# A change to a kernel

A Trainium2 kernel in raw Bass. Each change is traced through the code before it is run; then its result is given, and at the end why.

## The inputs

The reference program's inputs, by name, type and shape:

~~~text
x: float32 [32, 56, 128]
ctx_1024: float32 [32, 1500, 128]
L0_attn_w_qkv: float32 [128, 384]
L0_attn_proj_matrix: float32 [16, 8, 32]
L0_attn_w_out: float32 [128, 128]
L0_attn_b_out: float32 [128]
L0_xattn_Wq: float32 [128, 128]
L0_xattn_bq: float32 [128]
L0_xattn_Wk: float32 [128, 128]
L0_xattn_bk: float32 [128]
L0_xattn_Wv: float32 [128, 128]
L0_xattn_bv: float32 [128]
L0_xattn_Wo: float32 [128, 128]
L0_xattn_bo: float32 [128]
L0_ffn_W1: float32 [128, 512]
L0_ffn_b1: float32 [512]
L0_ffn_quantum_phases: float32 [512]
L0_ffn_quantum_weights_real: float32 [512]
L0_ffn_quantum_weights_imag: float32 [512]
L0_ffn_W2: float32 [512, 128]
L0_ffn_b2: float32 [128]
~~~

## The kernel

This version passes the check below. Parts that the changes do not touch are left out, as marked.

~~~python
from contextlib import ExitStack
import numpy as np
import concourse.bass as bass
from concourse import mybir
F32 = mybir.dt.float32
F16 = mybir.dt.float16
ALU = mybir.AluOpType
ACT = mybir.ActivationFunctionType
AX = mybir.AxisListType
P = 128
B, N, D = 32, 56, 128
S = 1500
# ... lines 13 to 16 left out
QUADS = B // 8
# ... lines 18 to 20 left out
HQ = H * N
KP = 125
KT = S // KP
KC = 3
CH = S // KC
MB = HQ // P
NM = MB * KC
# ... lines 28 to 30 left out
RING = 3
# ... lines 32 to 42 left out
for _name, _w in (("ident", P), ("wqT", P), ("wkT", P), ("wv", P), ("proj", H * FEAT), ("w_out", P),
# ... lines 44 to 46 left out
                  ("bk", 1), ("bv", 1), ("b1", 4), ("theta", 4), ("wr", 4), ("wi", 4)):
# ... lines 48 to 51 left out
def wait_past(engine, semaphore, count):
    if not isinstance(count, int) or count > 0:
        engine.wait_ge(semaphore, count)
def settle(engine, counter):
    engine.nop().then_inc(counter, 1)
STORE_ORDER = (0, 1, 3, 2)
END_SLOT = 2
X2T_STEPS = (2, 4, 6)
FBUF = 4
# ... lines 61 to 90 stand in the diff
    order = [("K", c) for c in range(KC)] + [("V", c) for c in range(KC)] + [("M", j) for j in range(NM)]
    return 2 + (order + [("X", 0)]).index((kind, i)) % 4
# ... lines 93 to 95 left out
        def w(name):
            at, width = PACK[name]
            return pack[:, at:at + width]
# ... lines 99 to 111 left out
def ln_stats(dve, src, stats, mv, sems, q):
    stats_done, var_ready, settled = sems
    for p in range(4):
        last = dve.bn_stats(stats[:, p, :], src[:, p * D:(p + 1) * D])
    last.then_inc(stats_done, 1)
    dve.wait_ge(stats_done, q + 1)
    settle(dve, settled)
    for p in range(4):
        last = dve.bn_aggr(mv[:, p, :], stats[:, p, :])
    last.then_inc(var_ready, 1)
def ln_apply(dve, src, dst, mv, std, rstd, std_ready, rstd_ready, q):
# ... lines 123 to 125 left out
    for p in range(4):
        last = dve.tensor_scalar(dst[:, p * D:(p + 1) * D], src[:, p * D:(p + 1) * D],
                                 mv[:, p, 0:1], rstd[:, p:p + 1], ALU.subtract, ALU.mult)
    return last
def decoder_block(nc, ctx_dram, x_dram, pack_dram, out_dram, m):
    pack, w, ident, eps, b2_all, wslots = (m[k] for k in ("pack", "w", "ident", "eps", "b2_all", "wslots"))
# ... lines 132 to 138 stand in the diff
        def sem(name):
            return stack.enter_context(nc.semaphore(name))
        wqp, wkp = sb("wqp", [P, H * FEAT]), sb("wkp", [P, H * FEAT])
        WkH, WkL = sb("WkH", [P, P], F16), sb("WkL", [P, P], F16)
        WvH, WvL = sb("WvH", [P, P], F16), sb("WvL", [P, P], F16)
# ... lines 144 to 161 left out
        qh = sb("qh", [P, B * SLOT], F16)
        ql = sb("ql", [P, B * SLOT], F16)
        q_stack = sb("q_stack", [96, G, B * SLOT], F16)
# ... lines 165 to 184 left out
        sp_settled, pool_settled, dve_settled = sem("sp_settled"), sem("pool_settled"), sem("dve_settled")
        mask_kv = w("maskKV").rearrange("p (e a c) -> p e a c", e=1, a=1).to_broadcast([P, 2, 8, 32])
# ... lines 187 to 193 stand in the diff
        v_ext = [sb(f"v_ext{i}", [P, KT, G, 48]) for i in range(2)]
        probs = sb("probs", [P, PBUF, HQ])
        mx = sb("mx", [P, NM])
        mrow = sb("mrow", [P, MB])
        m16, mT = sb("m16", [P, MB], F16), sb("mT", [MB, P], F16)
        ident16 = sb("ident16", [P, P], F16)
# ... lines 200 to 203 left out
        ready = {k: sem(f"unit_{k}") for k in "KVMXRY"}
        kh_done, kl_done, v_done, mx_done = sem("kh_done"), sem("kl_done"), sem("v_done"), sem("mx_done")
        m_fold, m_cast, m_ready, m_placed = sem("m_fold"), sem("m_cast"), sem("m_ready"), sem("m_placed")
        qd_ready, qm_ready, k_stacked = sem("qd_ready"), sem("qm_ready"), sem("k_stacked")
        s_ready, p_ready, pv_done = sem("s_ready"), sem("p_ready"), sem("pv_done")
        o_copied, r_inv, o_ready, y_added = sem("o_copied"), sem("r_inv"), sem("o_ready"), sem("y_added")
# ... lines 210 to 220 left out
        ln_stats_done, ln_var, ln_std, ln_rstd = ([sem(f"ln{k}_{what}") for k in (2, 3)]
# ... lines 222 to 228 left out
        UNITS = QUADS * G
        LAST = QUADS - 1
# ... lines 231 to 242 stand in the diff
                sp.dma_start(pack[:, 0:PACK_FIRST], pack_dram[:, 0:PACK_FIRST]).then_inc(pack_first, 16)
                sp.wait_ge(x_zeroed, 1)
                for e in range(2):
                    sp.dma_start(x_pairs[SLOT * e:SLOT * e + N, 0:4, :], x_view[e, :, 0:4, :]
                                 ).then_inc(x_first, 16)
                sp.dma_start(pack[:, PACK_FIRST:], pack_dram[:, PACK_FIRST:]).then_inc(pack_rest, 16)
                for e in range(2):
                    sp.dma_start(x_pairs[SLOT * e:SLOT * e + N, 4:, :], x_view[e, :, 4:, :]
                                 ).then_inc(x_rest, 16)
                def load(n, buf):
                    src = ctx_dram[bass.ds(n, 1), :, :].rearrange("o d s -> d (o s)")
                    sp.dma_start(c_in[:, buf, :], src).then_inc(c_loaded[buf], 16)
                load(0, 0)
                load(1, 1)
                def stack_q(q):
                    sp.wait_ge(ql_done, q + 1)
                    settle(sp, sp_settled)
                    wait_past(sp, q_stacked, q * 192)
                    if not isinstance(q, int):
                        settle(sp, sp_settled)
                    for c, part in enumerate((qh, ql, qh)):
                        for g in range(G):
                            sp.dma_start(q_stack[32 * c:32 * c + 32, g, bass.ds(q * QT, QT)],
                                         part[32 * g:32 * g + 32, bass.ds(q * QT, QT)]).then_inc(q_stacked, 16)
                stack_q(0)
                with sp.Fori(1, QUADS - 1) as q:
                    stack_q(q)
# ... lines 270 to 276 stand in the diff
                def place_m(n, u):
                    sp.wait_ge(m_ready, n + 1)
                    settle(sp, sp_settled)
                    sp.dma_start(q_diag[u][96:97, :].rearrange("o (r c) -> o r c", c=P), mT[:, :]).then_inc(m_placed, 16)
                sp.wait_ge(init, INIT)
                stack_k(0, 0)
                load(2, 0)
                sp.wait_ge(c_split, 2)
# ... lines 285 to 287 left out
                def body(b, u, stage2, load4):
                    if load4:
                        sp.wait_ge(c_split, b + 3)
                        settle(sp, sp_settled)
                        load(b + 4, u)
                    if stage2:
                        wait_past(sp, s_ready, b * KT)
                        settle(sp, sp_settled)
                        stack_k(b + 1, 1 - u)
                        place_m(b + 1, 1 - u)
                for b in range(2):
                    body(b, b, True, True)
                with sp.Fori(1, (B - 4) // 2) as i:
                    for u in range(2):
                        body(i * 2 + u, u, True, True)
                for b in range(B - 4, B):
                    body(b, b % 2, b + 1 < B, b + 4 < B)
                for count, q in enumerate(STORE_ORDER):
                    sp.wait_ge(out_ready, count + 1)
                    for e in range(2):
                        sp.dma_start(out_view[q, e, :, :, :],
                                     x_all[SLOT * e:SLOT * e + N, q, :].rearrange("r (p d) -> r p d", p=4)
                                     ).then_inc(stored, 16)
                sp.wait_ge(stored, QUADS * 32)
            @block.gpsimd
            def _(pool):
# ... lines 314 to 328 left out
                def add_b_out(q):
# ... lines 330 to 334 left out
                    nc.gpsimd.tensor_tensor(
                        xres[:, :].rearrange("p (a d) -> p a d", a=4), x_quad(q).rearrange("p (a d) -> p a d", a=4),
                        b_all[:, :].rearrange("p (o d) -> p o d", o=1).to_broadcast([P, 4, D]),
                        ALU.add).then_inc(xres_ready, 1)
# ... lines 339 to 344 left out
                def split(n, buf, half):
                    pool.wait_ge(c_loaded[buf], half * 16 + 16)
                    settle(pool, pool_settled)
                    nc.gpsimd.tensor_copy(c_hl[:, buf, 0, 0:S], c_in[:, buf, :]).then_inc(c_hi, 1)
                    pool.wait_ge(c_hi, n + 1)
                    nc.gpsimd.tensor_tensor(c_hl[:, buf, 1, 0:S], c_in[:, buf, :], c_hl[:, buf, 0, 0:S],
                                            ALU.subtract).then_inc(c_split, 1)
# ... lines 352 to 382 left out
                pool.wait_ge(ready["V"], KC)
                split(2, 0, 1)
                pool.wait_ge(q_stacked, 192 * QUADS)
                def body(b, pair, u, s1, s2, s3):
                    if s2:
                        wait_past(pool, s_ready, b * KT)
                        settle(pool, pool_settled)
                        diag_q(b + 1, 1 - u)
                    if s1:
                        pool.wait_ge(ready["M"], (b + 1) * NM)
                        settle(pool, pool_settled)
                        max_q(b + 2, u)
                    if s3:
                        pool.wait_ge(ready["V"], b * KC + 2 * KC)
                        split(b + 3, 1 - u, pair + 1 + u)
# ... lines 398 to 404 left out
                def add_b2(q):
                    pool.wait_ge(x2T_ps, q + 1)
                    xs = x_all[:, q, :].rearrange("p (a d) -> p a d", a=4)
                    nc.gpsimd.tensor_tensor(xs, xs, b2_all[:, :].rearrange("p (o d) -> p o d", o=1
                                                                           ).to_broadcast([P, 4, D]),
                                            ALU.add).then_inc(x2b_done, 1)
                for q in range(LAST):
                    add_b2(q)
                for k in range(UNITS):
                    pool.wait_ge(whole_ready, k + 1)
                    nc.gpsimd.tensor_tensor(turns[:, k % FBUF, :], turns[:, k % FBUF, :], whole[:, k % FBUF, :],
                                            ALU.subtract).then_inc(frac_ready, 1)
                add_b2(LAST)
            @block.scalar
            def _(act):
# ... lines 420 to 447 left out
                def denominators(q):
                    act.wait_ge(at_ps, q + 1)
                    nc.scalar.activation(den[:, :], banks[7], ACT.Identity, bias=eps_z[:, 0:1]).then_inc(den_done, 1)
# ... lines 451 to 456 left out
                def q_hi(q):
                    act.wait_ge(q_ps, q + 1)
                    nc.scalar.activation(qh[:, bass.ds(q * QT, QT)], banks[1], ACT.Identity,
                                         bias=w("bq")).then_inc(qh_done, 1)
                def exp(b, t):
                    act.wait_ge(s_ready, b * KT + t + 1)
                    wait_past(act, pv_done, b * KT + t - PBUF + 1)
                    nc.scalar.activation(probs[0:KP, t % PBUF, :].rearrange("p (a c) -> p a c", a=2),
                                         scores[t % 2][0:KP, :, 0:2 * GC], ACT.Exp, scale=SCALE).then_inc(p_ready, 1)
                def v_copy(n, i, u, bank):
                    act.wait_ge(ready["V"], n * 3 + i + 1)
                    nc.scalar.copy(v_ext[u][0:KP, 4 * i:4 * i + 4, :, 8:40],
                                   bank[0:KP, :].rearrange("p (t j c) -> p t j c", t=4, j=G)).then_inc(v_done, 1)
                def m_copy(n, bank):
# ... lines 471 to 482 stand in the diff
                with act.Fori(1, QUADS - 1) as q:
                    front(q, True, True)
# ... lines 485 to 494 stand in the diff
                act.wait_ge(turns_in, 1)
                nc.scalar.activation(ang[:, 3:5, :], ang[:, 1:3, :], ACT.Sin, scale=TWO_PI_BELOW).then_inc(sin_done, 1)
                root(QUADS - 1)
                x1_T(QUADS - 1)
# ... lines 499 to 519 stand in the diff
                                         bias=eps[:, 0:1]).then_inc(ln_std[k], 1)
                def x2_T(q):
# ... lines 522 to 528 stand in the diff
                body(B - 2, 0, False, True)
                root_f(0, 0, 4 * LAST, 1)
                body(B - 1, 1, False, False)
                def turn(k):
                    act.wait_ge(h_ps, k + 1)
                    nc.scalar.activation(turns[:, k % FBUF, :], banks[k % G], ACT.Identity,
# ... lines 535 to 537 left out
                for k in range(UNITS):
# ... lines 539 to 544 left out
                    if k == ROOT_UNIT:
                        root_f(0, 4 * LAST, 4 * QUADS, 2)
                    if k == ROOT_UNIT + 2:
                        x2_T(LAST)
                root_f(1, 0, 4 * LAST, LAST)
                root_f(1, 4 * LAST, 4 * QUADS, QUADS)
            @block.tensor
            def _(pe):
                pe.wait_ge(pack_first, 16)
                for i, name in enumerate(("wqT", "wkT")):
# ... lines 555 to 643 left out
                def unit(kind, i, n, u, bank, before):
                    if before is not None:
                        held, j, k = before
                        pe.wait_ge(DONE[held], k * PER[held] + j + 1)
                    if kind == "K":
                        if i == 0:
                            pe.wait_ge(c_split, n + 1)
                        for k, (wt, part) in enumerate(((WkH, 0), (WkH, 1), (WkL, 0))):
                            last = nc.tensor.matmul(bank[:, 0:CH], wt[:, :], c_hl[:, u, part, i * CH:(i + 1) * CH],
                                                    start=(k == 0), stop=(k == 2))
                    elif kind == "V":
                        for j in range(4):
                            at = (4 * i + j) * KP
# ... lines 657 to 669 stand in the diff
                    elif kind == "R":
                        pe.wait_ge(o_copied, n + 1)
                        nc.tensor.matmul(bank[:, 0:3 * N], w("selA"), o_sb[:, u, 0:3 * N], start=True, stop=True)
                        last = nc.tensor.matmul(bank[:, 3 * N:GC], w("selB"), o_sb[:, u, 3 * N:GC], start=True,
                                                stop=True)
                    else:
                        pe.wait_ge(o_ready, n * 2 + 2)
# ... lines 677 to 683 stand in the diff
                        pe.wait_ge(qd_ready, b + 1)
                        pe.wait_ge(m_placed, (b + 1) * 16)
                    wait_past(pe, p_ready, b * KT + t - 1)
# ... lines 687 to 691 left out
                def pv(b, t, u):
                    if t == 0:
                        pe.wait_ge(v_done, b * 3 + 3)
                        wait_past(pe, o_copied, b)
                    pe.wait_ge(p_ready, b * KT + t + 1)
                    for j in range(G):
                        at = j * GC
                        nc.tensor.matmul(O[32 * j:32 * j + 32, 0:3 * N], v_ext[u][0:KP, t, j, 0:32],
                                         probs[0:KP, t % PBUF, at:at + 3 * N], start=(t == 0), stop=(t == KT - 1),
                                         skip_group_check=True)
                    for j in range(G):
                        at = j * GC
                        last = nc.tensor.matmul(O[32 * j:32 * j + 16, 3 * N:GC], v_ext[u][0:KP, t, j, 32:48],
# ... lines 705 to 737 stand in the diff
                    for p in range(4):
                        last = nc.tensor.transpose(X2T_BANK[:, p * P:(p + 1) * P], x_all[:, q, p * D:(p + 1) * D],
                                                   ident)
                    last.then_inc(x2T_ps, 1)
                def hidden(k):
                    q, g = divmod(k, G)
# ... lines 744 to 748 left out
                def project(k):
                    q, g = divmod(k, G)
# ... lines 751 to 757 left out
                    if g == G - 1:
                        last.then_inc(f_ps, 1)
# ... lines 760 to 767 stand in the diff
                pe.wait_ge(pack_rest, 16)
                pe.wait_ge(split_done, 2)
# ... lines 770 to 772 left out
                early("K", 0, [0])
                queries(QUADS - 2)
                early("K", 0, range(1, KC))
                early("V", 0, range(KC))
                early("M", 0, range(0, 4))
                attend(QUADS - 1)
                early("M", 0, range(4, 8))
                out_projection(QUADS - 1)
                early("M", 0, range(8, 16))
                x1_T(QUADS - 1)
                early("M", 0, range(16, 19))
                queries(QUADS - 1)
                early("M", 0, range(19, NM))
                early("X", 0, [0])
                early("K1", 1, range(KC))
# ... lines 788 to 800 stand in the diff
                        unit("R", 0, B - 1, 1, ring[END_SLOT], None)
                        unit("Y", 0, B // 2 - 1, 0, ring[END_SLOT], None)
                    if k == ROOT_UNIT + 5:
                        x2_T(LAST)
# ... lines 805 to 809 left out
            def _(dve):
# ... lines 811 to 819 left out
                dve.memset(c_hl[:, :, :, S:S + 4], 0.0).then_inc(c_zeroed, 1)
                def feature(q, u):
# ... lines 822 to 827 left out
                    dve.scalar_tensor_tensor(dst, e_buf[:, u % 4, :], 1.0, relu_buf[:, u % 4, :], ALU.min,
                                             ALU.add).then_inc(feat_done, 1)
                def residual(q):
                    dve.wait_ge(yo_ps, q + 1)
                    dve.wait_ge(xres_ready, q + 1)
                    dve.tensor_tensor(xr[:, :], banks[1], xres[:, :], ALU.add).then_inc(xr_done, 1)
# ... lines 834 to 846 left out
                def q_lo(q):
                    dve.wait_ge(qh_done, q + 1)
                    dve.scalar_tensor_tensor(ql[:, bass.ds(q * QT, QT)], banks[1], w("bq"),
                                             qh[:, bass.ds(q * QT, QT)], ALU.add, ALU.subtract).then_inc(ql_done, 1)
# ... lines 851 to 877 left out
                for name, hi, lo in (("WkT", WkH, WkL), ("WvT", WvH, WvL)):
                    dve.tensor_tensor(lo[:, :], w(name), hi[:, :], ALU.subtract).then_inc(split_done, 1)
                for t in k_stack:
                    dve.memset(t[0:96, :, S:S + 4], 0.0).then_inc(init, 1)
                dve.memset(o_n[:, :, :, :], 0.0).then_inc(init, 1)
                steps = [0]
                def chain(ins):
                    ins.then_inc(c_step, 1)
                    steps[0] += 1
                    dve.wait_ge(c_step, steps[0])
# ... lines 888 to 890 left out
                chain(dve.tensor_scalar(n, n, ROUND, -ROUND, ALU.add, ALU.add))
                chain(dve.scalar_tensor_tensor(theta_r[:, :], n, -C1, theta, ALU.mult, ALU.add))
                chain(dve.scalar_tensor_tensor(theta_r[:, :], n, -C2, theta_r[:, :], ALU.mult, ALU.add))
                chain(dve.scalar_tensor_tensor(theta_r[:, :], n, -C3, theta_r[:, :], ALU.mult, ALU.add))
                chain(dve.tensor_scalar(f0, theta_r[:, :], INV2PI, None, ALU.mult))
                chain(dve.scalar_tensor_tensor(u_bias[:, :], w("b1"), 0.1 * INV2PI, f0, ALU.mult, ALU.add))
                chain(dve.tensor_scalar(f0, f0, 0.5, -0.5, ALU.min, ALU.max))
                chain(dve.tensor_scalar(f1, f0, 0.25, None, ALU.add))
                chain(dve.tensor_scalar(n, f1, ROUND, -ROUND, ALU.add, ALU.add))
                dve.tensor_tensor(f1, f1, n, ALU.subtract).then_inc(turns_in, 1)
                front(1, True)
# ... lines 902 to 918 stand in the diff
                                      ALU.max).then_inc(m_fold, 1)
                    dve.wait_ge(m_fold, n + 1)
                    wait_past(dve, ready["X"], n)
                    dve.tensor_scalar(m16[:, 0:MB], mrow[:, :], -1.0 / SHIFT, None, ALU.mult).then_inc(m_cast, 1)
                def invert(b, u, bank):
                    dve.wait_ge(ready["R"], b + 1)
                    dve.reciprocal(r_sb[:, u, :], bank[:, 0:GC]).then_inc(r_inv, 1)
                def scale_o(b, u):
                    dve.wait_ge(r_inv, b + 1)
                    dve.tensor_tensor(o_n[:, :, u, 0:N], o_sb[:, u, :].rearrange("p (s n) -> p s n", s=4),
                                      r_sb[:, u, :].rearrange("p (s n) -> p s n", s=4), ALU.mult).then_inc(o_ready, 1)
                def add_y(pair, bank):
                    dve.wait_ge(ready["Y"], pair + 1)
                    xs = x_pairs[:, bass.ds(pair, 1), :].rearrange("p o d -> p (o d)")
                    dve.tensor_tensor(xs, bank[:, 0:D], xs, ALU.add).then_inc(y_added, 1)
                def o_copy(b, u):
# ... lines 935 to 944 stand in the diff
                    m_max(0, i, banks[early_bank("M", i)])
                    if i == 3:
# ... lines 947 to 950 left out
                    if i == 12:
                        normalise(QUADS - 1)
# ... lines 953 to 959 stand in the diff
                chain(dve.tensor_tensor(ang[:, 5, :], ang[:, 5, :], ang[:, 6, :], ALU.add))
                chain(dve.scalar_tensor_tensor(s_coef[:, :], ang[:, 5, :], 0.1, w("wi"), ALU.mult, ALU.mult))
                def stats_of(k, pairs):
                    for a in pairs:
                        last = dve.bn_stats(stats_f[:, a, :], x_pairs[:, a, :])
                    last.then_inc(ln_stats_done[k], 1)
                def variances(k, pairs, count):
                    dve.wait_ge(ln_stats_done[k], count)
                    for a in pairs:
                        last = dve.bn_aggr(mv_f[:, k, a, :], stats_f[:, a, :])
                    last.then_inc(ln_var[k], 1)
                def invert_std(k, pairs, count):
                    dve.wait_ge(ln_std[k], count)
                    dve.reciprocal(rstd_f[:, k, pairs[0]:pairs[-1] + 1], std_f[:, k, pairs[0]:pairs[-1] + 1]
                                   ).then_inc(ln_rstd[k], 1)
                    dve.wait_ge(ln_rstd[k], count)
                def normalised(k, q):
                    for a in range(4 * q, 4 * q + 4):
                        last = dve.tensor_scalar(x_pairs[:, a, :], x_pairs[:, a, :], mv_f[:, k, a, 0:1],
                                                 rstd_f[:, k, a:a + 1], ALU.subtract, ALU.mult)
# ... lines 980 to 1013 stand in the diff
                body(B - 1, B // 2 - 1, 1, False, False, True)
                def rounded(k):
                    dve.wait_ge(turns_ready, k + 1)
                    wait_past(dve, frac_ready, k - FBUF + 1)
                    dve.tensor_scalar(whole[:, k % FBUF, :], turns[:, k % FBUF, :], ROUND, -ROUND, ALU.add,
                                      ALU.add).then_inc(whole_ready, 1)
                def modulated(k):
                    dve.wait_ge(sine_ready, k + 1)
                    dve.scalar_tensor_tensor(z[:, k % FBUF, :], sine[:, k % FBUF, :], s_coef[:, k % G:k % G + 1],
                                             banks[k % G], ALU.mult, ALU.add).then_inc(z_ready, 1)
                def relu(k):
# ... lines 1025 to 1027 left out
                    dve.tensor_scalar(hid[k // G % 2][:, k % G, :], z[:, k % FBUF, :], w("b1")[:, k % G:k % G + 1], 0.0,
                                      ALU.add, ALU.max).then_inc(hid_ready, 1)
                def sum3(q):
                    dve.wait_ge(f_ps, q + 1)
                    dve.wait_ge(x2b_done, q + 1)
                    dve.tensor_tensor(x_all[:, q, :], F_BANKS[q % 2], x_all[:, q, :], ALU.add).then_inc(y_done, 1)
                    dve.wait_ge(y_done, q + 1)
                    pairs = range(4 * q, 4 * q + 4)
# ... lines 1036 to 1041 stand in the diff
                scale_o(B - 1, 1)
                for k in range(UNITS):
                    modulated(k)
# ... lines 1045 to 1047 left out
                    if k == 0:
                        add_y(last_pair, ring[END_SLOT])
                    if k == 1:
                        dve.wait_ge(y_added, last_pair + 1)
                        stats_of(0, last_quad)
                        variances(0, last_quad, 2)
                    if k == ROOT_UNIT:
                        invert_std(0, last_quad, 2)
                        normalised(0, LAST).then_inc(x2_done, 1)
                    if k >= G + 2 and k % G == 2:
                        sum3(k // G - 1)
                invert_std(1, early, 1)
                normalised(1, 0).then_inc(out_ready, 1)
                sum3(LAST)
                normalised(1, 1).then_inc(out_ready, 1)
                invert_std(1, last_quad, 2)
                normalised(1, LAST).then_inc(out_ready, 1)
                normalised(1, 2).then_inc(out_ready, 1)
def pack_inputs(i):
    t = {name: np.zeros((P, width), np.float32) for name, (_, width) in PACK.items()}
    f = {k: np.asarray(v) for k, v in i.items()}
    part = np.arange(P)
    t["ident"][part, part] = 1
# ... lines 1071 to 1077 left out
    for h in range(H):
        j, s = divmod(h, 4)
        at = 32 * j + (8 + 8 * s if s < 3 else 0)
        t["WoSlots"][at:at + HD, s * P:(s + 1) * P] = f["L0_xattn_Wo"].T[h * HD:(h + 1) * HD]
    t["selA"][32 * (part // 32), part] = 1
    t["selB"][32 * (part // 32) + 8, part] = 1
    for h in range(4):
        t["maskKV"][32 * h:32 * h + 32, 8 * h:8 * h + 8] = 1
    for h in range(4):
        t["maskQ"][part % 32 // HD == h, h] = 1
    for h in range(H):
        t["maskM"][part // HD == h, h] = 1
    t["W1"][:] = f["L0_ffn_W1"]
    t["W2"][:] = f["L0_ffn_W2"].reshape(4, P, D).transpose(1, 0, 2).reshape(P, 4 * D)
    for name, key in (("bq", "L0_xattn_bq"), ("bk", "L0_xattn_bk"), ("bv", "L0_xattn_bv")):
        t[name][:, 0] = f[key]
    for name, key in (("b1", "L0_ffn_b1"), ("theta", "L0_ffn_quantum_phases"),
                      ("wr", "L0_ffn_quantum_weights_real"), ("wi", "L0_ffn_quantum_weights_imag")):
        t[name][:] = f[key].reshape(4, P).T
    for n, key in enumerate(("L0_attn_b_out", "L0_xattn_bo", "L0_ffn_b2")):
        t["rows"][0, n * P:(n + 1) * P] = f[key]
    return np.ascontiguousarray(np.concatenate([t[name] for name in PACK], axis=1))
# ... lines 1100 to 1106 stand in the diff
    out = nc.dram_tensor("out", (B, N, D), F32, kind="ExternalOutput").ap()
    build(nc, *drams, out)
    return run_bass_kernel_spmd(nc, [arrays], core_ids=[0]).results[0]["out"]
~~~

## The check

Each version is built for the chip and then run in the instruction-level simulator with its race detector on. The run must end, and the outputs must be finite and agree with the reference within bounds. A version can fail by a data race, a semaphore race, a deadlock, NaN or inf, wrong values, a read of memory that it has not written, or a refusal by the build. The simulator fills memory that was never written with NaN and refuses most reads of bytes that still belong to an earlier tile.

## Change 1, to the kernel above

~~~diff
--- before.py
+++ after.py
@@ -61,30 +61,46 @@
 PROJECT_LAG = 5
 AHEAD = 2
 ROOT_UNIT = 4
-M_COUNTS = (2, 2, 3, 2, 3, 2, 3, 2, 2)
-V_STEPS, Y_STEP = (0, 2, 4), 6
-X_STEP = 11
-TAIL = [("K", c) for c in range(KC)]
-def unit_plan(u):
-    steps = [[] for _ in range(KT)]
-    m = 0
-    for t, count in enumerate(M_COUNTS, start=1):
-        for _ in range(count):
-            steps[t].append(("M", m))
-            m += 1
-    for i, t in enumerate(V_STEPS):
-        steps[t].append(("V", i))
-    steps[X_STEP].append(("X", 0))
-    steps[0].insert(0, ("R", 0))
-    if u == 0:
-        steps[Y_STEP].insert(0, ("Y", 0))
+EARLY_M = 14
+U1_SHIFT = 1
+M_ORDER = [(r, c) for c in range(KC) for r in range(MB)]
+PLAN = ((("M1", "M1"), ()), (("V",), ("M1",)), (("R", "M1"), ("K",)), (("M1",), ("V",)),
+        (("M1",), ("K",)), (("M1",), ("V",)), (("K",), ("M2",)), (("M2",), ("X", "M2")),
+        (("Y", "M2"), ("M2", "M2")), (("M2", "M2"), ("M2",)), (("M2",), ("M2",)), (("M2", "M2"), ("M2",)))
+FIRST_COUNTS = (3, 3, 3, 3, 2)
+def unit_plan(u, first=False):
+    made = {"M1": 0 if first else EARLY_M}
+    steps = []
+    for t, parts in enumerate(PLAN):
+        step = []
+        for part in range(2):
+            kinds = list(parts[part])
+            if first and part == 0 and t < len(FIRST_COUNTS):
+                kinds += ["M1"] * FIRST_COUNTS[t]
+            units = []
+            for kind in kinds:
+                if kind == "Y" and u:
+                    continue
+                units.append((kind, made.get(kind, 0)))
+                made[kind] = made.get(kind, 0) + 1
+            step.append(units)
+        steps.append(step)
+    assert made["M1"] == NM and made["M2"] == EARLY_M and made["V"] == made["K"] == KC
     return steps
+def active(kind, s1, s2, before):
+    return {"K": s1, "M2": s1, "R": before, "Y": before}.get(kind, s2)
 def ring_slots():
-    rounds = [[unit for step in unit_plan(u) for unit in step] + TAIL for u in range(2)]
-    first, second = len(rounds[0]), len(rounds[1])
-    skip = -(first + second) % RING
-    return [{unit: k % RING for k, unit in enumerate(rounds[0])},
-            {unit: (first + k + (skip if unit in TAIL else 0)) % RING for k, unit in enumerate(rounds[1])}]
+    rounds = {}
+    for u, first in ((0, False), (1, False), (0, True)):
+        rounds[u, first] = [unit for step in unit_plan(u, first) for part in step for unit in part]
+    return {key: {unit: (k + key[0] * U1_SHIFT) % RING for k, unit in enumerate(units)}
+            for key, units in rounds.items()}
+def left_in_ring(slots, u, first, s1, s2, before):
+    left = {}
+    for (kind, i), slot in slots[u, first].items():
+        if active(kind, s1, s2, before):
+            left[slot] = (kind, i)
+    return left
 def early_bank(kind, i):
     if kind == "K1":
         return 4 + i
@@ -132,7 +148,7 @@
     x_all, psum, banks, u_bias, s_coef = (m[k] for k in ("x_all", "psum", "banks", "u_bias", "s_coef"))
     x_pairs = x_all[:, :, :].rearrange("p q (a d) -> p (q a) d", a=4)
     slots = ring_slots()
-    plans = [unit_plan(0), unit_plan(1)]
+    plans = {(u, first): unit_plan(u, first) for u, first in slots}
     with ExitStack() as stack:
         def sb(name, shape, dt=F32):
             return stack.enter_context(nc.sbuf_tensor(name, shape, dt))
@@ -187,7 +203,8 @@
         x_view = x_dram.rearrange("(a e) n d -> e n a d", e=2)
         c_in = sb("c_in", [P, 2, S])
         c_hl = sb("c_hl", [P, 2, 2, S + 4], F16)
-        kh, kl = sb("kh", [P, S], F16), sb("kl", [P, S], F16)
+        kh = [sb(f"kh{i}", [P, S], F16) for i in range(2)]
+        kl = [sb(f"kl{i}", [P, S], F16) for i in range(2)]
         k_stack = [sb(f"k_stack{i}", [P, G, S + 4], F16) for i in range(2)]
         q_diag = [sb(f"q_diag{i}", [P, HQ], F16) for i in range(2)]
         q_max = [sb(f"q_max{i}", [P, HQ], F16) for i in range(2)]
@@ -231,12 +248,12 @@
         W1, W2 = w("W1"), w("W2").rearrange("p (g n) -> p g n", g=G)
         out_view = out_dram.rearrange("(q p e) n d -> q e n p d", q=QUADS, e=2)
         X2T_BANK, F_BANKS = banks[5], (banks[4], banks[7])
-        assert 4 + slots[1]["R", 0] != 5
+        assert 4 + slots[1, False]["R", 0] != 5
         scores = [psum[:, 0:2, :], psum[:, 2:4, :]]
         ring = banks[4:7]
         O = banks[7]
-        PER = {"K": 3, "V": 3, "M": NM, "X": 1, "R": 1, "Y": 1}
-        DONE = {"K": kl_done, "V": v_done, "M": mx_done, "X": m_ready, "R": r_inv, "Y": y_added}
+        PER = {"K": KC, "V": KC, "M1": NM, "M2": NM, "X": 1, "R": 1, "Y": 1}
+        DONE = {"K": kl_done, "V": v_done, "M1": mx_done, "M2": mx_done, "X": m_ready, "R": r_inv, "Y": y_added}
         with nc.Block() as block:
             @block.sync
             def _(sp):
@@ -270,7 +287,7 @@
                 def stack_k(n, u):
                     sp.wait_ge(kl_done, (n + 1) * KC)
                     settle(sp, sp_settled)
-                    for c, part in enumerate((kh, kh, kl)):
+                    for c, part in enumerate((kh[u], kh[u], kl[u])):
                         for g in range(G):
                             sp.dma_start(k_stack[u][32 * c:32 * c + 32, g, 0:S],
                                          part[32 * g:32 * g + 32, :]).then_inc(k_stacked, 16)
@@ -471,12 +488,12 @@
                     act.wait_ge(ready["X"], n + 1)
                     wait_past(act, m_placed, n * 16)
                     nc.scalar.copy(mT[:, :], bank.bitcast(F16)[0:MB, 0:P]).then_inc(m_ready, 1)
-                def k_hi(n, i, bank):
+                def k_hi(n, i, u, bank):
                     act.wait_ge(ready["K"], n * 3 + i + 1)
                     if i == 0:
-                        wait_past(act, ready["M"], n * NM)
-                        wait_past(act, k_stacked, n * 192)
-                    nc.scalar.activation(kh[:, i * CH:(i + 1) * CH], bank[:, 0:CH], ACT.Identity,
+                        wait_past(act, ready["M"], (n - 1) * NM)
+                        wait_past(act, k_stacked, (n - 1) * 192)
+                    nc.scalar.activation(kh[u][:, i * CH:(i + 1) * CH], bank[:, 0:CH], ACT.Identity,
                                          bias=w("bk")).then_inc(kh_done, 1)
                 x_T(0)
                 front(0, False, True)
@@ -485,10 +502,10 @@
                 front(QUADS - 1, True, False)
                 x1_T(QUADS - 2)
                 act.wait_ge(init, INIT)
-                k_hi(0, 0, banks[early_bank("K", 0)])
+                k_hi(0, 0, 0, banks[early_bank("K", 0)])
                 q_hi(QUADS - 2)
                 for i in range(1, KC):
-                    k_hi(0, i, banks[early_bank("K", i)])
+                    k_hi(0, i, 0, banks[early_bank("K", i)])
                 for i in range(KC):
                     v_copy(0, i, 0, banks[early_bank("V", i)])
                 denominators(QUADS - 1)
@@ -499,21 +516,21 @@
                 q_hi(QUADS - 1)
                 m_copy(0, banks[early_bank("X", 0)])
                 for i in range(KC):
-                    k_hi(1, i, banks[early_bank("K1", i)])
-                def body(b, u, s1, s2):
+                    k_hi(1, i, 1, banks[early_bank("K1", i)])
+                def body(b, u, s1, s2, first=False):
                     for t in range(KT):
                         exp(b, t)
-                        for kind, i in plans[u][t]:
+                        for kind, i in plans[u, first][t][0] + plans[u, first][t][1]:
+                            bank = ring[slots[u, first][kind, i]]
                             if kind == "V" and s2:
-                                v_copy(b + 1, i, 1 - u, ring[slots[u][kind, i]])
+                                v_copy(b + 1, i, 1 - u, bank)
                             if kind == "X" and s2:
-                                m_copy(b + 1, ring[slots[u][kind, i]])
+                                m_copy(b + 1, bank)
+                            if kind == "K" and s1:
+                                k_hi(b + 2, i, u, bank)
                         if not s2:
                             if t in X2T_STEPS:
                                 x2_T(X2T_STEPS.index(t))
-                    if s1:
-                        for i in range(3):
-                            k_hi(b + 2, i, ring[slots[u]["K", i]])
                 def root_f(k, lo, hi, count):
                     act.wait_ge(ln_var[k], count)
                     nc.scalar.activation(std_f[:, k, lo:hi], mv_f[:, k, lo:hi, 1], ACT.Sqrt,
@@ -522,7 +539,7 @@
                     act.wait_ge(x2T_ps, q + 1)
                     nc.scalar.copy(x2T[:, q, :], X2T_BANK).then_inc(x2T_sb, 1)
                 for b in range(2):
-                    body(b, b % 2, True, True)
+                    body(b, b % 2, True, True, b == 0)
                 with act.Fori(1, B // 2 - 1) as i:
                     for u in range(2):
                         body(i * 2 + u, u, True, True)
@@ -657,13 +674,14 @@
                             for k, (part, wt) in enumerate(((0, WvH), (1, WvH), (0, WvL))):
                                 last = nc.tensor.matmul(bank[:, j * P:(j + 1) * P], c_hl[:, u, part, at:at + P],
                                                         wt[:, :], start=(k == 0), stop=(k == 2))
-                    elif kind == "M":
-                        r, c = divmod(i, KC)
+                    elif kind in ("M1", "M2"):
+                        r, c = M_ORDER[i]
+                        if r == 0:
+                            pe.wait_ge(kh_done, n * KC + c + 1)
                         if i == 0:
-                            pe.wait_ge(kh_done, n * KC + KC)
                             pe.wait_ge(qm_ready, n + 1)
                         last = nc.tensor.matmul(bank[:, 0:CH], q_max[u][:, r * P:(r + 1) * P],
-                                                kh[:, c * CH:(c + 1) * CH], start=True, stop=True)
+                                                kh[u][:, c * CH:(c + 1) * CH], start=True, stop=True)
                     elif kind == "X":
                         pe.wait_ge(m_cast, n + 1)
                         last = nc.tensor.transpose(bank.bitcast(F16)[0:MB, 0:P], m16[:, :], ident16[:, :])
@@ -677,7 +695,7 @@
                         for s in range(4):
                             last = nc.tensor.matmul(bank[:, 0:D], o_n[:, s, :, :].rearrange("p e n -> p (e n)"),
                                                     wslots[:, s, :], start=(s == 0), stop=(s == 3))
-                    last.then_inc(ready[kind], 1)
+                    last.then_inc(ready[kind[0]], 1)
                 def score(b, t, u):
                     if t == 0:
                         pe.wait_ge(k_stacked, (b + 1) * 16 * 12)
@@ -705,33 +723,35 @@
                                                 probs[0:KP, t % PBUF, at + 3 * N:at + GC], start=False,
                                                 stop=(t == KT - 1), skip_group_check=True)
                     last.then_inc(pv_done, 1)
-                def body(b, pair, u, s1, s2, before):
-                    held = [("X", 0, b)] * RING
-                    for c in range(KC):
-                        if s2:
-                            held[slots[1 - u]["K", c]] = ("K", c, b + 1)
+                def of_batch(kind, b, pair):
+                    return {"K": b + 2, "M2": b + 2, "R": b - 1, "Y": pair - 1}.get(kind, b + 1)
+                def body(b, pair, u, s1, s2, before, held):
+                    first = not before
+                    held = dict(held)
                     def go(kind, i):
-                        n = {"K": b + 2, "R": b - 1, "Y": pair - 1}.get(kind, b + 1)
-                        if {"K": s1, "R": before, "Y": before}.get(kind, s2):
-                            slot = slots[u][kind, i]
-                            unit(kind, i, n, u if kind == "K" else 1 - u, ring[slot], held[slot])
+                        if active(kind, s1, s2, before):
+                            n, slot = of_batch(kind, b, pair), slots[u, first][kind, i]
+                            unit(kind, i, n, u if kind in ("K", "M2") else 1 - u, ring[slot], held[slot])
                             held[slot] = (kind, i, n)
                     lag = 1 if s2 else 3
                     for t in range(KT):
                         score(b, t, u)
                         if not s2 and t in X2T_STEPS:
                             x2_T(X2T_STEPS.index(t))
-                        half = (len(plans[u][t]) + 1) // 2
-                        for kind, i in plans[u][t][:half]:
+                        for kind, i in plans[u, first][t][0]:
                             go(kind, i)
+                        if t == 0 and before:
+                            pv(b - 1, KT - 1, 1 - u)
                         if t >= lag:
                             pv(b, t - lag, u)
-                        for kind, i in plans[u][t][half:]:
+                        for kind, i in plans[u, first][t][1]:
                             go(kind, i)
-                    for c in range(KC):
-                        go("K", c)
-                        if c < lag:
-                            pv(b, KT - lag + c, u)
+                    if not s2:
+                        for t in range(KT - lag, KT):
+                            pv(b, t, u)
+                def held_by(b, pair, u, s1, s2, before):
+                    left = left_in_ring(slots, u, not before, s1, s2, before)
+                    return {slot: (kind, i, of_batch(kind, b, pair)) for slot, (kind, i) in left.items()}
                 def x2_T(q):
                     pe.wait_ge(x2_done, q + 1)
                     wait_past(pe, x2T_sb, q)
@@ -760,8 +780,8 @@
                 def early(kind, n, units):
                     for i in units:
                         bank = early_bank(kind, i)
-                        unit(kind[0], i, n, n, banks[bank], held[bank])
-                        held[bank] = (kind[0], i, n)
+                        unit({"K1": "K", "M": "M1"}.get(kind, kind), i, n, n, banks[bank], held[bank])
+                        held[bank] = ({"K1": "K", "M": "M1"}.get(kind, kind), i, n)
                 held = [None] * 8
                 pe.wait_ge(init, INIT)
                 pe.wait_ge(c_zeroed, 1)
@@ -788,13 +808,14 @@
                 pe.wait_ge(ql_done, QUADS)
                 pe.wait_ge(row_done, 3)
                 pe.wait_ge(o_zeroed, 1)
-                for b in range(2):
-                    body(b, 0, b % 2, True, True, b > 0)
+                body(0, 0, 0, True, True, False, {s: held[4 + s] for s in range(RING)})
+                body(1, 0, 1, True, True, True, held_by(0, 0, 0, True, True, False))
                 with pe.Fori(1, B // 2 - 1) as i:
-                    for u in range(2):
-                        body(i * 2 + u, i, u, True, True, True)
-                for b in range(B - 2, B):
-                    body(b, b // 2, b % 2, b + 2 < B, b + 1 < B, True)
+                    body(i * 2, i, 0, True, True, True, held_by(i * 2 - 1, i - 1, 1, True, True, True))
+                    body(i * 2 + 1, i, 1, True, True, True, held_by(i * 2, i, 0, True, True, True))
+                last = B // 2 - 1
+                body(B - 2, last, 0, False, True, True, held_by(B - 3, last - 1, 1, True, True, True))
+                body(B - 1, last, 1, False, False, True, held_by(B - 2, last, 0, False, True, True))
                 pe.wait_ge(p_ready, B * KT)
                 for k in range(UNITS + PROJECT_LAG):
                     if k == G:
@@ -902,17 +923,19 @@
                 with dve.Fori(2, QUADS - 1) as q:
                     front(q, True)
                 front(QUADS - 1, True, True)
-                def k_lo(n, i, bank):
+                def k_lo(n, i, u, bank):
                     dve.wait_ge(kh_done, n * 3 + i + 1)
                     if i == 0:
-                        wait_past(dve, k_stacked, n * 192)
-                    dve.scalar_tensor_tensor(kl[:, i * CH:(i + 1) * CH], bank[:, 0:CH], w("bk"),
-                                             kh[:, i * CH:(i + 1) * CH], ALU.add, ALU.subtract).then_inc(kl_done, 1)
+                        wait_past(dve, k_stacked, (n - 1) * 192)
+                    dve.scalar_tensor_tensor(kl[u][:, i * CH:(i + 1) * CH], bank[:, 0:CH], w("bk"),
+                                             kh[u][:, i * CH:(i + 1) * CH], ALU.add, ALU.subtract).then_inc(kl_done, 1)
                 def m_max(n, i, bank):
                     dve.wait_ge(ready["M"], n * NM + i + 1)
                     if i == 0:
                         wait_past(dve, m_fold, n)
-                    dve.tensor_reduce(mx[:, i:i + 1], bank[:, 0:CH], AX.X, ALU.max).then_inc(mx_done, 1)
+                    r, c = M_ORDER[i]
+                    dve.tensor_reduce(mx[:, r * KC + c:r * KC + c + 1], bank[:, 0:CH], AX.X,
+                                      ALU.max).then_inc(mx_done, 1)
                 def m_row(n):
                     dve.wait_ge(mx_done, (n + 1) * NM)
                     dve.tensor_reduce(mrow[:, :], mx[:, :].rearrange("p (r c) -> p r c", c=KC), AX.X,
@@ -935,10 +958,10 @@
                     dve.wait_ge(pv_done, b * KT + KT)
                     dve.tensor_copy(o_sb[:, u, :], O[:, 0:GC]).then_inc(o_copied, 1)
                 normalise(QUADS - 2)
-                k_lo(0, 0, banks[early_bank("K", 0)])
+                k_lo(0, 0, 0, banks[early_bank("K", 0)])
                 q_lo(QUADS - 2)
                 for i in range(1, KC):
-                    k_lo(0, i, banks[early_bank("K", i)])
+                    k_lo(0, i, 0, banks[early_bank("K", i)])
                 dve.wait_ge(row_ps, 2)
                 dve.tensor_tensor(wslots[0:1, 0, :], banks[0][0:1, 0:P], m["bo_row"], ALU.add).then_inc(row_done, 1)
                 for i in range(NM):
@@ -953,7 +976,7 @@
                 m_row(0)
                 q_lo(QUADS - 1)
                 for i in range(KC):
-                    k_lo(1, i, banks[early_bank("K1", i)])
+                    k_lo(1, i, 1, banks[early_bank("K1", i)])
                 dve.wait_ge(sin_done, 1)
                 chain(dve.tensor_tensor(ang[:, 5, :], cs, w("wr"), ALU.mult))
                 chain(dve.tensor_tensor(ang[:, 6, :], sn, w("wi"), ALU.mult))
@@ -980,34 +1003,41 @@
                     return last
                 early = range(4 * LAST)
                 def body(b, pair, u, s1, s2, before):
+                    first = not before
+                    late = []
                     for t in range(KT):
-                        for kind, i in plans[u][t]:
-                            if kind in "MRY":
-                                bank = ring[slots[u][kind, i]]
-                            if kind == "M" and s2:
-                                m_max(b + 1, i, bank)
-                                if i == NM - 1:
-                                    m_row(b + 1)
-                                    if not s1:
-                                        dve.wait_ge(y_added, 4 * LAST)
-                                        stats_of(0, early)
-                                        variances(0, early, 1)
-                            if kind == "R" and before:
-                                invert(b - 1, 1 - u, bank)
-                                scale_o(b - 1, 1 - u)
-                            if kind == "Y" and before:
-                                add_y(pair - 1, bank)
-                    for i in range(KC):
-                        if s1:
-                            k_lo(b + 2, i, ring[slots[u]["K", i]])
-                        if i == 0:
-                            o_copy(b, u)
+                        due, late = late, []
+                        for part in range(2):
+                            for kind, i in plans[u, first][t][part]:
+                                bank = ring[slots[u, first][kind, i]]
+                                if kind == "M1" and s2:
+                                    m_max(b + 1, i, bank)
+                                    if i == NM - 1:
+                                        m_row(b + 1)
+                                        if not s1:
+                                            dve.wait_ge(y_added, 4 * LAST)
+                                            stats_of(0, early)
+                                            variances(0, early, 1)
+                                if kind == "M2" and s1:
+                                    m_max(b + 2, i, bank)
+                                if kind == "R" and before:
+                                    invert(b - 1, 1 - u, bank)
+                                    scale_o(b - 1, 1 - u)
+                                if kind == "Y" and before:
+                                    add_y(pair - 1, bank)
+                                if kind == "K" and s1:
+                                    late.append(i)
+                            if t == 0 and part == 0 and before and s2:
+                                o_copy(b - 1, 1 - u)
+                        for i in due:
+                            k_lo(b + 2, i, u, ring[slots[u, first]["K", i]])
                 for b in range(2):
                     body(b, 0, b, True, True, b > 0)
                 with dve.Fori(1, B // 2 - 1) as i:
                     for u in range(2):
                         body(i * 2 + u, i, u, True, True, True)
                 body(B - 2, B // 2 - 1, 0, False, True, True)
+                o_copy(B - 2, 0)
                 invert_std(0, early, 1)
                 for q in range(LAST):
                     normalised(0, q).then_inc(x2_done, 1)
@@ -1036,6 +1066,7 @@
                     stats_of(1, pairs)
                     variances(1, pairs, q + 1)
                 last_pair, last_quad = B // 2 - 1, range(4 * LAST, 4 * QUADS)
+                o_copy(B - 1, 1)
                 for k in range(AHEAD):
                     rounded(k)
                 invert(B - 1, 1, ring[END_SLOT])
@@ -1100,7 +1131,7 @@
 def kernel(**inputs):
     import concourse.bacc as bacc
     from concourse.bass_utils import run_bass_kernel_spmd
-    nc = bacc.Bacc("TRN2", target_bir_lowering=False, num_devices=1)
+    nc = bacc.Bacc("TRN2", target_bir_lowering=False, num_devices=1, dynamic_dma_scratch_size=1024)
     arrays = {"ctx_in": np.ascontiguousarray(np.asarray(inputs["ctx_1024"]).transpose(0, 2, 1)), "x_in": np.ascontiguousarray(inputs["x"]),
               "pack_in": pack_inputs(inputs)}
     drams = [nc.dram_tensor(name, a.shape, F32, kind="ExternalInput").ap() for name, a in arrays.items()]
~~~

### Trace

1. Hunks in diff order.
- Plan: `PLAN`, `FIRST_COUNTS`, `EARLY_M = 14` and `M_ORDER` replace the old step lists. `ring_slots` gives slot k % 3 per unit index (banks 4 to 6), with a shift for u = 1.
- Buffers: `plans` is keyed by (u, first). `kh` and `kl` become pairs.
- Tables: `PER` and `DONE` gain M1 and M2; the R-slot assert is rekeyed.
- SP: `stack_k` reads `kh[u]`, `kl[u]`.
- ACT: `k_hi` waits on counts of n-1 and moves into the t loop; `m_copy` and `v_copy` take new slots.
- PE: M units follow `M_ORDER` and wait on `kh_done` per chunk. `body` takes `held`, and the last `pv` of a batch moves into the next body.
- DVE: `k_lo` waits on n-1 and is deferred through `late`/`due`. `m_max` permutes columns. `o_copy` moves to t = 0 of the next body.
- Build: `dynamic_dma_scratch_size=1024`.

2. Are the plan's counts right? `maskM` with `HD` and the heads `h` imply HQ = 896, so MB = 7 and NM = 21 (the `H` line is left out). In a usual body, M1 occurs at t0 twice and at t1 to t5 once each: 7, and 14 + 7 = 21. M2 from t6 to t11 is 1+2+3+3+2+3 = 14. V and K are 3 each. In the first body `FIRST_COUNTS` adds 14, and 14 + 7 = 21. The build's assert holds.

3. Is `kh[u]` overwritten too early? In body b, `k_hi(b+2, 0, u)` waits `ready["M"]` >= (b+1)*21 and `k_stacked` >= (b+1)*192. These cover batch b, the previous holder of `kh[u]`. M2 for b+2 reads `kh[u]` after `kh_done` n*3+c+1, and c reaches only 1 in its 14 units. The overwrite closes, provided the `k_stacked` count can be trusted.

4. Can it be? `stack_k(b+1)` is issued after `s_ready` b*12 and `kl_done` (b+2)*3. Formerly `k_lo(b+1)` waited `k_stacked` (b+1)*192, which ordered the twelve DMAs of batch b before those of b+1. Now `wait_past(dve, k_stacked, (n - 1) * 192)` covers only b-1's stack, and `k_hi` likewise. The scores of batch b-1 need only b*192. For b >= 1 no printed wait makes SP see batch b's stack land before b+1's is issued. The Trainium skill's page on DMA says that completion is not FIFO per issuing engine, and that two DMAs in flight on one semaphore can fill each other's count. So `pe.wait_ge(k_stacked, (b + 1) * 16 * 12)` can be met by mixed increments. This is a possible semaphore race, kept for ranking.

5. `mx`: `m_max(n, 0)` waits `m_fold` >= n, so M2 of batch b+2 starts after `m_row(b+1)`. In plan order M1 20 falls at t5 and M2 0 at t6. `mx[:, r * KC + c]` agrees with the fold's `(r c)` layout. Sound.

6. `o_copy(b-1)` on DVE at t0 follows part 0's M1 maxima; PE issues `pv(b-1, 11)` at t0 after the same part. `pv(b, 0)` at t1 waits `o_copied` b, and R at t2 also waits b. No cycle here. For B-2, `o_copy(B - 2, 0)` stands after that body, and PE issues its last `pv` at t0 of body B-1.

7. Now the deferred `k_lo` against the ring. On PE each unit first executes `pe.wait_ge(DONE[held], k * PER[held] + j + 1)` for the slot's holder, and K maps to `kl_done`. On DVE, `due, late = late, []` opens step t, both parts' `m_max` run, and only then `for i in due:` issues `k_lo`. Can an M in step t+1 need the slot that K still holds?

8. Body 0, u = 0, first plan, indices by hand:
- t0: M1 at 0 to 4.
- t1: V 5, M1 6 to 8, then M1 9.
- t2: R 10 (inactive but numbered), M1 11 to 14, then K0 at 15.
- t3 part 0: M1 at 16, 17, 18, 19; part 1: V 20.

Slots: K0 is 15 % 3 = 0; 16 is slot 1; 17 is slot 2; 18 is slot 0. K is active since s1 is True, so `held[0]` = ("K", 0, 2) when unit 18 is issued.

9. Unit 18 is M1 number 15: five at t0, four at t1, four at t2, so t3 starts at number 13. PE waits `kl_done` >= 2*3+0+1 = 7 before its matmul. The seventh increment comes only from `k_lo(2, 0, 0, ...)`, because batches 0 and 1 give 6.

10. DVE at t3 has due = [0]. It runs `m_max(1, 13)`, `m_max(1, 14)`, then `m_max(1, 15)`, which waits `ready["M"]` >= 21 + 15 + 1 = 37. The 37th increment is unit 18's own `last.then_inc(ready[kind[0]], 1)`. `k_lo(2, 0)` is behind that wait in DVE's program. PE waits for DVE and DVE waits for PE.

11. Could another engine give either count? `kl_done` is incremented in printed code only by `k_lo`, and M's `ready` only by PE units. ACT's `k_hi(2, 0)` can finish, but it raises `kh_done`, not `kl_done`. PE's matmuls run in program order, so no later M can supply 37. The cycle closes on every schedule.

12. Is it peculiar to body 0? The usual u = 0 plan has K0 at 6, K1 at 10, K2 at 13, M2 at 14 and 15, X at 16, M2 at 17. K0's slot returns at 9 (t4), after its `k_lo` at the end of t3. K1's slot returns at 13 (t6), also safe. K2's slot 1 returns at X 16 in t7, whose wait is `kl_done` for K2. DVE at t7 wants `m_max` of units 15 and 17 before `k_lo` K2, and 17 follows X on PE. A middle trip would lock too. In the last bodies s1 is False and K is absent.

13. Remaining places. The R slot for u = 1 is index 4, and (4+1) % 3 = 2, so bank 6; the assert and `END_SLOT = 2` agree. The second `kh`, `kl` add 6000 bytes per partition while the build argument shrinks DMA scratch; the SBUF total cannot be formed from the printed lines. All printed DMAs are on the sync queue.

14. Weighing. The certain fault is the wait cycle in body 0 at t = 3: PE's M1 number 15 waits for `kl_done` 7 while DVE's `m_max(1, 15)` stands ahead of `k_lo(2, 0)`. The `k_stacked` ordering gap of step 4 is second: it is possible. The forecast is a run that stops with PE and DVE waiting on each other.

Verdict before the run: it deadlocks (chance of passing: 4 in 100).

### Result

The version deadlocked.

~~~text
DeadlockException: Deadlock detected!
simulate(): machine quiescent with 43 timeline(s) still parked — deadlock:
  core 0 I-2022: parked on SemWait { wait: SyncWait { sync_type: semaphore, id: 161, ant_name: Some("kl_done"), wait_mode: sem_ge_imm, wait_value: Some(7), wait_reg: None }, receive_overhead_ns: 29 }
  core 0 I-257: parked on SemWait { wait: SyncWait { sync_type: semaphore, id: 166, ant_name: Some("m_ready"), wait_mode: sem_ge_imm, wait_value: Some(2), wait_reg: None }, receive_overhead_ns: 0 }
  core 0 I-4203: parked on SemWait { wait: SyncWait { sync_type: semaphore, id: 156, ant_name: Some("unit_M"), wait_mode: sem_ge_imm, wait_value: Some(37), wait_reg: None }, receive_overhead_ns: 7 }
[cut]
~~~

## Trying a fix

Steps 7 to 10 found it: `kl_done` 7 is PE's wait before unit 18, `unit_M` 37 is DVE's `m_max(1, 15)`. Issuing `due` `k_lo` before a step's maxima also cures step 12's trip. Step 4's unordered `k_stacked` increments need an SP wait. The message is cut.

~~~diff
--- before.py
+++ after.py
@@ -286,4 +286,6 @@
                     stack_q(q)
                 def stack_k(n, u):
+                    wait_past(sp, k_stacked, n * 192)
+                    settle(sp, sp_settled)
                     sp.wait_ge(kl_done, (n + 1) * KC)
                     settle(sp, sp_settled)
@@ -1008,4 +1010,6 @@
                     for t in range(KT):
                         due, late = late, []
+                        for i in due:
+                            k_lo(b + 2, i, u, ring[slots[u, first]["K", i]])
                         for part in range(2):
                             for kind, i in plans[u, first][t][part]:
@@ -1030,6 +1034,4 @@
                             if t == 0 and part == 0 and before and s2:
                                 o_copy(b - 1, 1 - u)
-                        for i in due:
-                            k_lo(b + 2, i, u, ring[slots[u, first]["K", i]])
                 for b in range(2):
                     body(b, 0, b, True, True, b > 0)
~~~

Each `k_lo` now needs only a K unit and `k_hi` of the previous step, so `kl_done` 7 arrives before `m_max(1, 13)`. K2 is released before X in t7. SP waits only for stacks already issued, so its wait closes no cycle and orders each batch's `k_stacked` increments. Remaining risks are the left-out pool and PE lines, and a race that the early stop hid; a pass is more likely than not. Chance of passing: 76 in 100.

The patched version passed the check.

The run confirms that both edits together build and pass; it was not run on a chip, and neither edit was tested alone. The patch cures the cycle. The forecast's "needs only a K unit and `k_hi`" leaves out one wait for chunk 0: `k_lo` also waits for `(n - 1) * 192` on `k_stacked`, a count that its `k_hi` has already waited for. A late `k_hi` now holds back the next step's maxima, and successive batches' stack DMAs no longer overlap.

## Why change 1 failed

The rule comes from the code: a wait must not stand ahead, in its engine's program, of an increment that the awaited engine needs first. Before the change, K units closed the PE body and `k_lo` closed the DVE body, so `kl_done` rose before the next body's maxima.

A second rule covers `k_stacked`: an increment that a wait did not count must be ordered after the wait or after the increments it counted. Formerly `k_lo(b+1)` waited for batch b's stack, so SP could not issue the next one sooner.

A chip would hang too (not run). The Trainium skill's page on debugging hangs names unsatisfiable semaphore waits as a cause, and its PSUM page calls the VectorE queue strict FIFO.

The trace in hindsight. Steps 8 to 10 decided it and hold. Step 12's lock in a usual body also recounts (K2 at 13, X at 16, M2 at 17), but no run reached it. Step 2's 896 and step 13's unformed SBUF total rest on left-out lines; the result shows that the build passed.

Step 4's second fault follows from the printed waits, but neither run settles it: the printed part of the message reports no race, and the patched version was not tried without its SP wait. The patched version does not have it, since `wait_past(sp, k_stacked, n * 192)` in `stack_k` makes each batch's twelve DMAs wait for the earlier ones to land.

To carry over. When a change delays one engine's release of a ring slot, find the next unit in that slot and check that the releasing engine does not wait, directly or through another engine, for that unit or a later one before the release. Repeat this for each variant of the plan, the first body included.
